# A change to a kernel

A Trainium2 kernel in Tile. Each change is traced through the code before it is run; then its result is given, and at the end why.

## The inputs

From the reference program:

~~~python
kernel_name = 'mk_conv_attn_hybrid_d4_conv_nchw96_39dfa1'
~~~

The reference program's inputs, by name, type and shape:

~~~text
x: float32 [16, 96, 56, 56]
L0_conv_w_pw1: float32 [576, 96]
L0_conv_bn1_g: float32 [576]
L0_conv_bn1_b: float32 [576]
L0_conv_bn1_m: float32 [576]
L0_conv_bn1_v: float32 [576]
L0_conv_w_dw: float32 [576, 1, 3, 3]
L0_conv_bnd_g: float32 [576]
L0_conv_bnd_b: float32 [576]
L0_conv_bnd_m: float32 [576]
L0_conv_bnd_v: float32 [576]
L0_conv_w_pw2: float32 [96, 576]
L0_conv_bn2_g: float32 [96]
L0_conv_bn2_b: float32 [96]
L0_conv_bn2_m: float32 [96]
L0_conv_bn2_v: float32 [96]
L0_conv_w_mask: float32 [1, 96]
L0_conv_b_mask: float32 [1]
L0_conv_w_sal: float32 [576, 96]
L0_conv_b_sal: float32 [576]
L1_conv_norm1_g: float32 [96]
L1_conv_norm1_b: float32 [96]
L1_conv_in_proj_w: float32 [192, 96]
L1_conv_conv_w: float32 [192, 1, 3, 3]
L1_conv_x_proj_w: float32 [4, 8, 192]
L1_conv_dt_projs_w: float32 [4, 192, 6]
L1_conv_dt_projs_b: float32 [4, 192]
L1_conv_A_logs: float32 [768, 1]
L1_conv_Ds: float32 [768]
L1_conv_out_norm_g: float32 [192]
L1_conv_out_norm_b: float32 [192]
L1_conv_out_proj_w: float32 [96, 192]
L1_conv_norm2_g: float32 [96]
L1_conv_norm2_b: float32 [96]
L1_conv_fc1_w: float32 [384, 96]
L1_conv_fc1_b: float32 [384]
L1_conv_fc2_w: float32 [96, 384]
L1_conv_fc2_b: float32 [96]
L2_attn_w1: float32 [192, 96]
L2_attn_bn1_gamma: float32 [192]
L2_attn_bn1_beta: float32 [192]
L2_attn_bn1_mean: float32 [192]
L2_attn_bn1_var: float32 [192]
L2_attn_r: float32 [192, 192]
L2_attn_i: float32 [192, 192]
L2_attn_rb: float32 [192]
L2_attn_ib: float32 [192]
L2_attn_w2: float32 [96, 192]
L2_attn_bn2_gamma: float32 [96]
L2_attn_bn2_beta: float32 [96]
L2_attn_bn2_mean: float32 [96]
L2_attn_bn2_var: float32 [96]
L2_ffn_W1: float32 [384, 96]
L2_ffn_b1: float32 [384]
L2_ffn_W2: float32 [96, 384]
L2_ffn_b2: float32 [96]
L3_attn_w1: float32 [192, 96]
L3_attn_bn1_gamma: float32 [192]
L3_attn_bn1_beta: float32 [192]
L3_attn_bn1_mean: float32 [192]
L3_attn_bn1_var: float32 [192]
L3_attn_r: float32 [192, 192]
L3_attn_i: float32 [192, 192]
L3_attn_rb: float32 [192]
L3_attn_ib: float32 [192]
L3_attn_w2: float32 [96, 192]
L3_attn_bn2_gamma: float32 [96]
L3_attn_bn2_beta: float32 [96]
L3_attn_bn2_mean: float32 [96]
L3_attn_bn2_var: float32 [96]
L3_ffn_W1: float32 [384, 96]
L3_ffn_b1: float32 [384]
L3_ffn_W2: float32 [96, 384]
L3_ffn_b2: float32 [96]
~~~

## The kernel

This version passes the check below. Parts that the changes do not touch are left out, as marked.

~~~python
# ... lines 1 to 3 stand in the diff
import concourse.tile as tile
from concourse import mybir
from concourse.masks import make_identity
F32 = mybir.dt.float32
F16 = mybir.dt.float16
F8 = mybir.dt.float8e5
AF = mybir.ActivationFunctionType
ALU = mybir.AluOpType
AX = mybir.AxisListType
PSUM = bass.MemoryType.PSUM
B, C, S = 16, 96, 56
L = S * S
HID, DIN, MLP, FF = 576, 192, 384, 384
HW = 192
R = 6
P = 128
T = 448
NT = L // T
ROWS = T // S
Q = 112
# ... lines 24 to 32 stand in the diff
    out = np.zeros((n * P,) + v.shape[1:], v.dtype)
    out[: v.shape[0]] = v
    return np.ascontiguousarray(np.moveaxis(out.reshape((n, P) + v.shape[1:]), 0, 1))
def by_scan(a):
    cols = []
    for f, s in ((0, 1), (2, 3)):
        cols += [a[f, :P], a[s, :P], np.concatenate([a[f, P:], a[s, P:]])]
    return np.ascontiguousarray(np.stack(cols, axis=1))
ROW = {0: 0, 2: 6, 1: 64, 3: 70}
ROW_BC = {0: 12, 2: 14, 1: 76, 3: 78}
ROW_ONE = 32
NROW = 80
TILES = [((0, P),), ((1, P),), ((0, 64), (1, 64)), ((2, P),), ((3, P),), ((2, 64), (3, 64))]
def packed(x):
    f = np.float32
    o = {"x": x["x"].reshape(B, C, L)}
    cat = np.concatenate
    def g(layer):
        return lambda name: np.asarray(x[f"{layer}_{name}"])
    w = g("L0_conv")
    o["l0_w1"] = w("w_pw1").T
    o["l0_w2"] = rows128(w("w_pw2").T, 5)
    o["l0_dw"] = rows128(w("w_dw").reshape(HID, 9), 5)
    bn = [w(f"{n}_{v}") for n in ("bn1", "bnd") for v in "gbmv"]
    o["l0_bn"] = np.moveaxis(rows128(np.stack(bn, 1), 5), 2, 1)
    o["l0_bn2"] = np.stack([w(f"bn2_{v}") for v in "gbmv"], 1)
    o["l0_mask"] = np.repeat(w("w_mask").T, C, 1)
    o["l0_bmask"] = np.repeat(w("b_mask")[None], C, 0)
    o["l0_sal"] = cat([w("w_sal").T, w("b_sal")[None]])
    w = g("L1_conv")
    o["l1_n1"] = np.stack([w("norm1_g"), w("norm1_b")], 1)
    o["l1_n2"] = np.stack([w("norm2_g"), w("norm2_b")], 1)
    o["l1_no"] = rows128(np.stack([w("out_norm_g"), w("out_norm_b")], 1), 2)
    o["l1_in"] = w("in_proj_w").T
    cw = w("conv_w").reshape(DIN, 3, 3)
    mixed = cat([cw[P:], cw[P:].transpose(0, 2, 1)])
    o["l1_cw"] = np.stack([cw[:P], mixed], 1).reshape(P, 2, 9)
    xp = w("x_proj_w")
    plain = np.zeros((DIN, 64), f)
    turned = np.zeros((DIN, 64), f)
    for k in range(4):
        to, base = (turned, 64) if k % 2 else (plain, 0)
        to[:, ROW[k] - base : ROW[k] - base + R] = xp[k, :R].T
        to[:, ROW_BC[k] - base : ROW_BC[k] - base + 2] = xp[k, R:].T
    o["l1_xp"] = np.stack([plain[:P], turned[:P]], 1)
    o["l1_xpm"] = cat([plain[P:], turned[P:]])
    wdt = np.zeros((NROW, 6, P), f)
    one = np.zeros((2, NROW, 6, P), f)
    for i, halves in enumerate(TILES):
        at = 0
        for k, n in halves:
            d = slice(0, P) if n == P else slice(P, DIN)
            cols = slice(at, at + n)
            wdt[ROW[k] : ROW[k] + R, i, cols] = w("dt_projs_w")[k, d].T
            wdt[ROW_ONE, i, cols] = w("dt_projs_b")[k, d]
            for j in range(2):
                one[j, ROW_BC[k] + j, i, cols] = 1.0
            at += n
    o["l1_dt"], o["k_b"], o["k_c"] = wdt, one[0], one[1]
    o["k_one"] = np.zeros((NROW, 1), f)
    o["k_one"][ROW_ONE] = 1.0
    o["l1_a"] = by_scan(w("A_logs").reshape(4, DIN))
    o["l1_d"] = rows128(w("Ds").reshape(4, DIN).T, 2)
    o["l1_out"] = rows128(w("out_proj_w").T, 2)
    o["l1_fc1"] = w("fc1_w").T
    o["l1_fc1b"] = rows128(w("fc1_b"), 3)
    o["l1_fc2"] = rows128(w("fc2_w").T, 3)
    o["l1_fc2b"] = w("fc2_b")[:, None]
# ... lines 101 to 132 stand in the diff
    return {k: np.ascontiguousarray(v if v.dtype == f else v.astype(f)) for k, v in o.items()}
class Phase:
    def __init__(self, ctx, tc, src, name):
        self.tc, self.nc, self.src = tc, tc.nc, src
        pool = lambda n, b, **k: ctx.enter_context(tc.tile_pool(name=f"{name}_{n}", bufs=b, **k))
        self.const, self.work, self.pool = pool("c", 1), pool("w", 2), pool
        self.dma_turn = 0
    def c(self, shape, name, dtype=F32):
        return self.const.tile(shape, dtype, tag=name, name=name)
    def dma(self, out, in_):
        self.dma_turn ^= 1
        (self.nc.sync if self.dma_turn else self.nc.gpsimd).dma_start(out, in_)
    def load(self, name):
        a = self.src[name]
        t = self.c(list(a.shape), name)
        self.dma(t, a)
        return t
    def loads(self, *names):
        return [self.load(n) for n in names]
    def folded_bn(self, gbmv, shape, name):
        nc = self.nc
        gm, b, m, v = gbmv
        half = self.c(shape, f"{name}_h")
        nc.vector.memset(half, -0.5)
        s, t = self.c(shape, f"{name}_s"), self.c(shape, f"{name}_t")
        nc.vector.tensor_scalar(t, v, EPS, None, ALU.add)
        nc.gpsimd.tensor_tensor(s, t, half, ALU.pow)
        nc.vector.tensor_tensor(s, s, gm, ALU.mult)
        nc.vector.tensor_tensor(t, m, s, ALU.mult)
        nc.vector.tensor_tensor(t, b, t, ALU.subtract)
        return s, t
    def norm_constants(self):
        nc = self.nc
        self.ident = self.c([P, P], "ident")
        make_identity(nc, self.ident)
        self.ones = self.c([Q, P], "ones")
        nc.vector.memset(self.ones, 1.0)
        self.nhalf = self.c([Q, NQ], "nhalf")
        nc.vector.memset(self.nhalf, -0.5)
    def norm(self, m, parts, outs, ps):
        nc = self.nc
        cm, inv = self.cmat[m], self.inv[m]
        sizes = [p.shape[0] for p in parts]
        cs, sqs = [], []
        for j, n in enumerate(sizes):
            pc = ps.tile([P, 512], F32, tag="ps", name="pc")
            for i, p in enumerate(parts):
                nc.tensor.matmul(
                    pc[:n, :T], cm[: sizes[i], i, P * j : P * j + n], p,
                    start=i == 0, stop=i == len(parts) - 1,
                )
            c = self.work.tile([P, T], F32, tag=f"ln_c{j}", name="ln_c")[:n]
            nc.scalar.copy(c, pc[:n, :T])
            sq = self.work.tile([P, T], F32, tag=f"ln_s{j}", name="ln_s")[:n]
            nc.scalar.activation(sq, pc[:n, :T], AF.Square)
            cs.append(c)
            sqs.append(sq)
        yield
        pv = ps.tile([P, 512], F32, tag="ps", name="pv")
        for q in range(NQ):
            for i, sq in enumerate(sqs):
                nc.tensor.matmul(
                    pv[:Q, q : q + 1], sq[:, Q * q : Q * q + Q], inv[: sizes[i]],
                    start=i == 0, stop=i == len(sqs) - 1,
                )
        v = self.work.tile([Q, NQ], F32, tag="ln_v", name="ln_v")
        nc.vector.tensor_scalar(v, pv[:Q, :NQ], EPS, None, ALU.add)
        r = self.work.tile([Q, NQ], F32, tag="ln_r", name="ln_r")
        nc.gpsimd.tensor_tensor(r, v, self.nhalf, ALU.pow)
        d = self.work.tile([Q, NQ, Q], F32, tag="ln_d", name="ln_d")
        nc.gpsimd.tensor_tensor(
            d,
            self.ident[:Q, :Q].unsqueeze(1).to_broadcast([Q, NQ, Q]),
            r.unsqueeze(2).to_broadcast([Q, NQ, Q]),
            ALU.mult,
        )
        yield
        n = max(sizes)
        pr = ps.tile([P, 512], F32, tag="ps", name="pr")
        nc.tensor.matmul(pr[:n, :T], self.ones[:, :n], d.rearrange("p q t -> p (q t)"), start=True, stop=True)
        for c, out, k in zip(cs, outs or cs, sizes, strict=True):
            narrow = {"saturate": False} if out.dtype == F8 else {}
            nc.vector.tensor_tensor(out, c, pr[:k, :T], ALU.mult, **narrow)
        return outs or cs
def together(*lanes):
    lanes = list(lanes)
    while lanes:
        lanes = [lane for lane in lanes if next(lane, lane) is not lane]
def image(ap):
    return ap.rearrange("c (h w) -> c h w", w=S)
def turned(ap):
    return ap.rearrange("c (h w) -> c w h", w=S)
def depthwise(nc, acc, padded, w):
    out = image(acc)
    for k in range(9):
        view = padded[:, k // 3 : k // 3 + S, k % 3 : k % 3 + S]
        if k == 0:
            nc.vector.tensor_scalar(out, view, w[:, 0:1], None, ALU.mult)
        else:
            nc.vector.scalar_tensor_tensor(out, view, w[:, k : k + 1], out, ALU.mult, ALU.add)
        yield
def padded_images(ph, n):
    tiles = []
    for i in range(n):
        t = ph.c([P, S + 2, S + 2], f"pad{i}")
        ph.nc.gpsimd.memset(t, 0.0)
        tiles.append(t)
    return tiles
def layer0(ctx, tc, src, dst):
    ph = Phase(ctx, tc, src, "l0")
    nc, work = ph.nc, ph.work
    ps = ph.pool("ps", 8, space=PSUM)
    xs, accs, outs = ph.pool("x", 3), ph.pool("acc", 8), ph.pool("o", 3)
    w1, w2, dw, bn, bn2, mask, bmask, sal = ph.loads(
        "l0_w1", "l0_w2", "l0_dw", "l0_bn", "l0_bn2", "l0_mask", "l0_bmask", "l0_sal"
    )
    s1, t1 = ph.folded_bn([bn[:, i] for i in range(4)], [P, 5], "bn1")
    sd, td = ph.folded_bn([bn[:, i] for i in range(4, 8)], [P, 5], "bnd")
    s2, t2 = ph.folded_bn([bn2[:, i : i + 1] for i in range(4)], [C, 1], "bn2")
    nmask = ph.c([C, 1], "nmask")
    nc.vector.tensor_scalar(nmask, bmask, -1.0, None, ALU.mult)
    ident, ones = ph.c([P, P], "ident"), ph.c([P, P], "ones")
    make_identity(nc, ident)
    nc.vector.memset(ones, 1.0)
    pads = padded_images(ph, 3)
    for b in range(B):
        x = xs.tile([C, L], F32, tag="x", name="x")
        nc.sync.dma_start(x, src["x"][b])
        total = work.tile([C, 1], F32, tag="total", name="total")
        nc.vector.tensor_reduce(total, x, AX.X, ALU.add)
        mean = work.tile([C + 1, 1], F32, tag="mean", name="mean")
        nc.vector.memset(mean, 1.0)
        nc.vector.tensor_scalar(mean[:C], total, 1.0 / L, None, ALU.mult)
        wide = work.tile([C + 1, P], F32, tag="wide", name="wide")
        nc.vector.tensor_scalar(wide, ones[: C + 1], mean, None, ALU.mult)
        row = work.tile([P, HID], F32, tag="row", name="row")
        for h in range(2):
            cols = slice(h * HID // 2, (h + 1) * HID // 2)
            p = ps.tile([P, 512], F32, tag="ps", name="p_sal")
            nc.tensor.matmul(p[:, : HID // 2], wide, sal[:, cols], start=True, stop=True)
            nc.scalar.activation(row[:, cols], p[:, : HID // 2], AF.Sigmoid)
        col = work.tile([P, 5], F32, tag="col", name="col")
        above = work.tile([P, 5], F32, tag="above", name="above")
        nc.vector.memset(above, 0.0)
        for j, n in enumerate(SIZES):
            own = work.tile([P, P], F32, tag="own", name="own")
# ... lines 279 to 282 left out
            more = work.tile([P, HID], F32, tag="more", name="more")
# ... lines 284 to 294 left out
        for j, n in enumerate(SIZES):
            pad = pads[(b * len(SIZES) + j) % len(pads)]
            for t in range(NT):
                p = ps.tile([P, 512], F32, tag="ps", name="p1")
                nc.tensor.matmul(p[:n, :T], w1[:, P * j : P * j + n], x[:, T * t : T * t + T], start=True, stop=True)
                nc.scalar.activation(
                    pad[:n, 1 + ROWS * t : 1 + ROWS * t + ROWS, 1 : 1 + S], image(p[:n, :T]), AF.Relu,
                    bias=t1[:n, j : j + 1], scale=s1[:n, j : j + 1],
# ... lines 303 to 307 left out
        for t in range(NT):
            cols = slice(T * t, T * t + T)
            p = ps.tile([P, 512], F32, tag="ps", name="p2")
# ... lines 311 to 314 left out
            pm = ps.tile([P, 512], F32, tag="ps", name="pm")
# ... lines 316 to 320 left out
def layer1(ctx, tc, src, given, dst):
    ph = Phase(ctx, tc, src, "l1")
    nc, work = ph.nc, ph.work
    ps, ps2 = ph.pool("ps", 4, space=PSUM), ph.pool("ps2", 4, space=PSUM)
# ... lines 325 to 329 left out
    ph.cmat = {m: ph.load(f"k_c{m}") for m in (C, DIN)}
    ph.inv = {m: ph.load(f"k_i{m}") for m in (C, DIN)}
    win, n1, n2, no, cw, xp, xpm, wdt, kb, kc, kone, alog, ds, wout, fc1, fc1b, fc2, fc2b = ph.loads(
# ... lines 333 to 336 left out
    p = ps.tile([P, 512], F32, tag="ps", name="p_b")
    nc.tensor.matmul(p[:, 0:1], win[:, :P], n1[:, 1:2], start=True, stop=True)
    for half in range(2):
# ... lines 340 to 343 left out
    p = ps.tile([P, 512], F32, tag="ps", name="p_b")
# ... lines 345 to 348 left out
    p = ps.tile([P, 512], F32, tag="ps", name="p_b")
# ... lines 350 to 361 left out
    def load(b):
        x = xs.tile([C, L], F32, tag="x", name="x")
        nc.sync.dma_start(x, given[b])
        return x
    def front(x, made):
        xn = big(us, C, "xn")
        for t in range(NT):
            cols = slice(T * t, T * t + T)
            yield from ph.norm(C, [x[:, cols]], [xn[:, cols]], ps2)
        for j in range(2):
            for t in range(NT):
                yield
                p = ps2.tile([P, 512], F32, tag="ps", name="p_in")
                if j == 0:
                    nc.tensor.matmul(p[:, :T], win[:, :P], xn[:, T * t : T * t + T], start=True, stop=True)
                else:
                    nc.tensor.matmul(p[:64, :T], win[:, P:], xn[:, T * t : T * t + T], start=True, stop=True)
                    nc.tensor.matmul(
                        p[64:, :T], win[:, P:], turned(xn)[:, ROWS * t : ROWS * t + ROWS], start=True, stop=True
                    )
                nc.scalar.activation(
                    pad[:, 1 + ROWS * t : 1 + ROWS * t + ROWS, 1 : 1 + S], image(p[:, :T]), AF.Identity,
                    bias=b_in[:, j : j + 1],
                )
            u = big(us, P, f"u{j}")
            yield from depthwise(nc, u, pad, cw[:, j])
            nc.scalar.activation(u, u, AF.Silu)
            made.append(u)
# ... lines 390 to 392 left out
        for t in range(NT):
            cols = slice(T * t, T * t + T)
            nc.gpsimd.tensor_copy(image(u0t[:, cols]), turned(u0)[:, ROWS * t : ROWS * t + ROWS])
            yield
            p = ps2.tile([P, 512], F32, tag="ps", name="p_x")
            nc.tensor.matmul(p[:64, :T], xp[:, 0], u0[:, cols], start=True, stop=False)
            nc.tensor.matmul(p[:64, :T], xpm[:64], um[:64, cols], start=False, stop=True)
            nc.tensor.matmul(p[64:NROW, :T], xp[:, 1, : NROW - 64], u0t[:, cols], start=True, stop=False)
            nc.tensor.matmul(p[64:NROW, :T], xpm[64:, : NROW - 64], um[64:, cols], start=False, stop=True)
            nc.scalar.activation(proj[:, cols], p[:NROW, :T], AF.Identity, bias=kone)
    def scanned(u0, um, u0t, proj):
        def steps(group, i):
            pds = []
            e, g = (steep.tile([P, 2, T], F32, tag=n, name=n) for n in ("e", "g"))
            for k, t in enumerate(group):
                pd = ps2.tile([P, 512], F32, tag="ps", name="pd")[:, :T]
                nc.tensor.matmul(pd, wdt[:, i], proj[:, T * t : T * t + T], start=True, stop=True)
                nc.scalar.activation(e[:, k], pd, AF.Abs)
                pds.append(pd)
            n = len(group)
            nc.scalar.activation(e[:, :n], e[:, :n], AF.Exp, scale=-1.0)
            nc.scalar.activation(g[:, :n], e[:, :n], AF.Ln, bias=1.0)
            return pds, e, g
        before = {}
        def scan(group, i, made):
            u, y, add = scans[i]
            back = i >= 3
            for k, t in enumerate(group):
                cols = slice(T * t, T * t + T)
                pd, e, g = made[0][k], made[1][:, k], made[2][:, k]
                one = chunk("one")
                nc.scalar.activation(one, e, AF.Identity, bias=1.0)
                nc.vector.scalar_tensor_tensor(g, one, -1.0, g, ALU.add, ALU.subtract)
                nc.gpsimd.tensor_tensor(e, e, g, ALU.subtract)
                dt = e
                nc.vector.scalar_tensor_tensor(dt, pd, 0.0, e, ALU.max, ALU.add)
                pb, pc = (ps.tile([P, 512], F32, tag="ps", name=n)[:, :T] for n in ("pb", "pcc"))
                for p, w in ((pb, kb), (pc, kc)):
                    nc.tensor.matmul(p, w[:, i], proj[:, cols], start=True, stop=True)
                a = chunk("a")
                nc.scalar.activation(a, dt, AF.Exp, scale=aneg[:, i : i + 1])
                bb = chunk("bb")
                nc.gpsimd.tensor_tensor(bb, dt, u[:, cols], ALU.mult)
                nc.vector.tensor_tensor(bb, bb, pb, ALU.mult)
                h = chunk("h")
                if back:
                    first = before[i][:, 0:1] if i in before else 0.0
                    nc.vector.tensor_tensor_scan(h[:, ::-1], a[:, ::-1], bb[:, ::-1], first, ALU.mult, ALU.add)
                else:
                    first = before[i][:, T - 1 : T] if i in before else 0.0
                    nc.vector.tensor_tensor_scan(h, a, bb, first, ALU.mult, ALU.add)
                before[i] = h
                if add:
                    hc = chunk("hc")
                    nc.vector.tensor_tensor(hc, h, pc, ALU.mult)
                    nc.gpsimd.tensor_tensor(y[:, cols], y[:, cols], hc, ALU.add)
                else:
                    nc.vector.tensor_tensor(y[:, cols], h, pc, ALU.mult)
# ... lines 451 to 453 left out
        for i in (1, 4, 0, 3, 2, 5):
            order = list(range(NT))[:: -1 if i >= 3 else 1]
            units += [(order[k : k + 2], i) for k in range(0, NT, 2)]
        made = steps(*units[0])
        for (group, i), after in zip(units, units[1:] + [None], strict=True):
            ahead = steps(*after) if after else None
            if i == 2 and 2 not in scans:
                nc.vector.scalar_tensor_tensor(y0, u0, dsum[:, 0:1], y0, ALU.mult, ALU.add)
                nc.gpsimd.tensor_tensor(image(y0), image(y0), turned(y0t), ALU.add)
                ym = big(ys, P, "ym")
                scans |= {2: (um, ym, False), 5: (um, ym, True)}
            scan(group, i, made)
            made = ahead
        y1 = ym[:64]
        nc.vector.scalar_tensor_tensor(y1, um[:64], dsum[:64, 1:2], y1, ALU.mult, ALU.add)
        other = big(ys, 64, "other")
        nc.scalar.copy(image(other), turned(ym[64:]))
        nc.gpsimd.tensor_tensor(y1, y1, other, ALU.add)
        return y0, y1
    def back(b, x, y0, y1, chunks, ps):
        for t in chunks:
            cols = slice(T * t, T * t + T)
            yn = yield from ph.norm(DIN, [y0[:, cols], y1[:, cols]], None, ps)
            yield
            p = ps.tile([P, 512], F32, tag="ps", name="p_o")
            for j, n in enumerate((P, 64)):
                nc.tensor.matmul(p[:C, :T], wout[:n, j], yn[j], start=j == 0, stop=j == 1)
            z = work.tile([C, T], F32, tag="z", name="z", bufs=3)
            nc.vector.scalar_tensor_tensor(z, p[:C, :T], b_out, x[:, cols], ALU.add, ALU.add)
            yield
            (zn,) = yield from ph.norm(C, [z], None, ps)
            yield
            hid = work.tile([P, 3, T], F32, tag="hid", name="hid")
            for j in range(3):
                p = ps.tile([P, 512], F32, tag="ps", name="p_f")
                nc.tensor.matmul(p[:, :T], fc1[:, P * j : P * j + P], zn, start=True, stop=True)
                nc.scalar.activation(hid[:, j], p[:, :T], AF.Gelu, bias=b_fc1[:, j : j + 1])
            yield
            p = ps.tile([P, 512], F32, tag="ps", name="p_g")
            for j in range(3):
                nc.tensor.matmul(p[:C, :T], fc2[:, j], hid[:, j], start=j == 0, stop=j == 2)
            nc.vector.scalar_tensor_tensor(z, p[:C, :T], fc2b, z, ALU.add, ALU.add)
            nc.gpsimd.tensor_tensor(z, z, x[:, cols], ALU.add)
            nc.sync.dma_start(dst[b][:, cols], z)
            yield
    x, made = load(0), []
    together(front(x, made))
    for b in range(B):
        later = load(b + 1) if b + 1 < B else None
        y0, y1 = scanned(*made)
        made = []
        together(
            back(b, x, y0, y1, range(0, NT, 2), ps), back(b, x, y0, y1, range(1, NT, 2), ps2),
# ... lines 507 to 667 stand in the diff
    nc = bacc.Bacc("TRN2", target_bir_lowering=False, num_devices=1)
    arrays = {f"in_{k}": v for k, v in packed(inputs).items()}
    src = {k[3:]: nc.dram_tensor(k, v.shape, F32, kind="ExternalInput").ap() for k, v in arrays.items()}
    out = nc.dram_tensor("out", (B, C, L), F32, kind="ExternalOutput").ap()
    between = [nc.dram_tensor(f"x{i}", (B, C, L), F32, kind="Internal").ap() for i in (1, 2)]
    for layer, ends in (
        (layer0, (between[0],)), (layer1, (between[0], between[1])), (layers23, (between[1], out)),
    ):
        with tile.TileContext(nc) as tc, ExitStack() as ctx:
            layer(ctx, tc, src, *ends)
    r = run_bass_kernel_spmd(nc, [arrays], core_ids=[0])
    return r.results[0]["out"].reshape(B, C, S, S)
~~~

## The check

Each version is built for the chip and then run in the instruction-level simulator with its race detector on. The run must end, and the outputs must be finite and agree with the reference within bounds. A version can fail by a data race, a semaphore race, a deadlock, NaN or inf, wrong values, a read of memory that it has not written, or a refusal by the build. The simulator fills memory that was never written with NaN and refuses most reads of bytes that still belong to an earlier tile. Tile gives a tile its slot at its first write; tiles of one tag take their slots in the order in which the code first writes them, while other ready work may be reordered; a deadlock over slots is found when the kernel is built.

## Change 1, to the kernel above

~~~diff
--- before.py
+++ after.py
@@ -1,3 +1,4 @@
+import heapq
 import numpy as np
 from contextlib import ExitStack
 import concourse.bass as bass
@@ -24,9 +25,8 @@
 NQ = T // Q
 EPS = 1e-5
 TOPK = 288
-G = 4
-NG = S // G
-DG = 8
+M = 28
+KH = 32
 SIZES = [128, 128, 128, 128, 64]
 def rows128(v, n):
     v = np.asarray(v)
@@ -101,32 +101,38 @@
     for i, n in enumerate((2, 3)):
         w = g(f"L{n}_attn")
         half = lambda v: np.moveaxis(v.reshape((2, C) + v.shape[1:]), 0, 1)
+        three = lambda v: np.moveaxis(cat([v, v]).reshape((3, P) + v.shape[1:]), 0, 1)
         o[f"a{i}_w1"] = half(w("w1"))
         o[f"a{i}_bn1"] = half(np.stack([w(f"bn1_{v}") for v in ("gamma", "beta", "mean", "var")], 1))
-        turn = [np.diagonal(w("r")), np.diagonal(w("i"))]
-        o[f"a{i}_z"] = np.repeat(np.stack(turn), S, 0)
-        o[f"a{i}_b"] = np.zeros((2 * S, HW), f)
-        o[f"a{i}_b"][0], o[f"a{i}_b"][S] = w("rb"), w("ib")
-        o[f"a{i}_w2"] = half(w("w2").T)
+        turn = [np.diagonal(w("r")), np.diagonal(w("i")), w("rb"), w("ib")]
+        o[f"a{i}_z"] = np.moveaxis(three(np.stack(turn, 1)), 2, 1)
+        o[f"a{i}_w2"] = three(w("w2").T).transpose(2, 1, 0)
         o[f"a{i}_bn2"] = np.stack([w(f"bn2_{v}") for v in ("gamma", "beta", "mean", "var")], 1)
         w = g(f"L{n}_ffn")
         o[f"f{i}_w1"] = w("W1").T
         o[f"f{i}_b1"] = rows128(w("b1"), 3)
         o[f"f{i}_w2"] = rows128(w("W2").T, 3)
-        o[f"f{i}_b2"] = w("b2")[:, None]
+        o[f"f{i}_b2"] = np.repeat(w("b2")[None], Q, 0)
     n = np.arange(S, dtype=np.float64)
     short = 2 * np.pi * np.outer(n, n) / S
-    long = 2 * np.pi / L * n[:, None, None] * (n[None, :, None] + S * n[None, None, :])
     def ahead(t):
         c, s = np.cos(t), np.sin(t)
         return cat([cat([c, -s], -1), cat([s, c], -1)], 0)
     def back(t):
         c, s = np.cos(t), np.sin(t)
         return cat([cat([c, s], -1), cat([-s, c], -1)], 0)
-    o["k_f1"] = ahead(short) / S
-    o["k_f2"] = ahead(long)
+    o["k_f2"] = ahead(short)
     o["k_f3"] = back(short)
-    o["k_f4"] = back(long)[:, :, :S] / S
+    f1, f4 = np.zeros((S, 2, M, 2, 2, KH)), np.zeros((2, 2, KH, M, S, 2))
+    k1 = np.arange(S // 2 + 1)
+    weight = np.where((k1 == 0) | (k1 == S // 2), 0.5, 1.0) / S
+    for j in range(2):
+        for m in range(M):
+            t = 2 * np.pi / L * np.outer(S * n + 28 * j + m, k1)
+            f1[:, j, m, j, 0, : len(k1)], f1[:, j, m, j, 1, : len(k1)] = np.cos(t) / S, -np.sin(t) / S
+            f4[j, 0, : len(k1), m, :, j] = (weight * np.cos(t)).T
+            f4[j, 1, : len(k1), m, :, j] = (-weight * np.sin(t)).T
+    o["k_f1"], o["k_f4"] = f1.reshape(Q, M, P), f4.reshape(P, M, Q)
     for m in (C, DIN):
         o[f"k_c{m}"] = rows128(np.eye(m) - 1.0 / m, -(-m // P))
         o[f"k_i{m}"] = np.full((P, 1), 1.0 / m)
@@ -507,161 +513,307 @@
             *([front(later, made)] if b + 1 < B else []),
         )
         x = later
+def in_order(*tasks):
+    heap, count, now = [], 0, 0.0
+    for t in tasks:
+        heapq.heappush(heap, (0.0, count, t, None))
+        count += 1
+    while heap:
+        ready, _, t, parent = heapq.heappop(heap)
+        now = max(now, ready)
+        got = next(t, None)
+        if got is None:
+            if parent is None:
+                continue
+            parent[1] -= 1
+            if parent[1]:
+                continue
+            t, parent, ready = parent[0], parent[2], now
+        elif isinstance(got, list):
+            up = [t, len(got), parent]
+            for child in got:
+                heapq.heappush(heap, (now, count, child, up))
+                count += 1
+            continue
+        else:
+            now += got[0]
+            ready = now + got[1]
+        heapq.heappush(heap, (ready, count, t, parent))
+        count += 1
 def layers23(ctx, tc, src, given, dst):
     ph = Phase(ctx, tc, src, "l2")
     nc, work = ph.nc, ph.work
-    ps = ph.pool("ps", 2, space=PSUM)
-    pairs = ph.pool("ps2", 3, space=PSUM)
+    pairs = ph.pool("ps2", 4, space=PSUM)
     ts, dram = ph.pool("t", 2), ph.pool("d", 2, space=bass.MemoryType.DRAM)
-    pair = lambda name: pairs.tile([P, 2, 512], F32, tag="ps2", name=name)
-    K2 = 2 * S
-    ph.norm_constants()
-    ph.cmat, ph.inv = {C: ph.load(f"k_c{C}")}, {C: ph.load(f"k_i{C}")}
+    pair = lambda name, cell=P: pairs.tile([P, 1024 // cell, cell], F32, tag="ps2", name=name)
+    ident = ph.c([P, P], "ident")
+    make_identity(nc, ident)
+    nhalf = ph.c([Q, 16], "nhalf")
+    nc.vector.memset(nhalf, -0.5)
     f1, f2, f3, f4 = ph.loads("k_f1", "k_f2", "k_f3", "k_f4")
     weights = []
+    stage, used = work.tile([P, L], F32, tag="x", name="stage", bufs=1), 0
+    def staged(shape, name=None):
+        nonlocal used
+        n = int(np.prod(shape[1:]))
+        a = stage[: shape[0], used : used + n]
+        used += n
+        if len(shape) == 3:
+            a = a.rearrange("p (j n) -> p j n", j=shape[1])
+        if name:
+            ph.dma(a, src[name])
+        return a
     for i in range(2):
-        w = {n: ph.load(f"{n[0]}{i}_{n[1:]}") for n in (
-            "aw1", "abn1", "az", "ab", "aw2", "abn2", "fw1", "fb1", "fw2", "fb2")}
+        w = {n: ph.load(f"{n[0]}{i}_{n[1:]}") for n in ("abn1", "az", "abn2", "fb1")}
+        for n in ("aw1", "aw2", "fw1", "fw2", "fb2"):
+            name = f"{n[0]}{i}_{n[1:]}"
+            w[n] = staged(src[name].shape, name)
         s, t = ph.folded_bn([w["abn1"][:, :, k] for k in range(4)], [C, 2], f"bn1_{i}")
-        wide = ph.c([C, 2, C + 1], f"wide{i}")
+        wide = staged([C, 2, C + 1])
+        mean = ph.c([C, 2], f"wmean{i}")
         first = ph.c([C + 1, HW], f"first{i}")
+        nc.vector.tensor_reduce(mean, w["aw1"], AX.X, ALU.add)
+        nc.vector.tensor_scalar(mean, mean, 1.0 / C, None, ALU.mult)
         for h in range(2):
-            nc.vector.tensor_scalar(wide[:, h, :C], w["aw1"][:, h], s[:, h : h + 1], None, ALU.mult)
+            nc.vector.tensor_scalar(
+                wide[:, h, :C], w["aw1"][:, h], mean[:, h : h + 1], s[:, h : h + 1], ALU.subtract, ALU.mult
+            )
             nc.vector.tensor_copy(wide[:, h, C:], t[:, h : h + 1])
-            p = ps.tile([P, 512], F32, tag="ps", name="p_w")
-            nc.tensor.transpose(p[: C + 1, :C], wide[:, h], ph.ident[:C, :C])
-            nc.vector.tensor_copy(first[:, C * h : C * h + C], p[: C + 1, :C])
+            p = pair("p_w")
+            nc.tensor.transpose(p[: C + 1, 0, :C], wide[:, h], ident[:C, :C])
+            nc.vector.tensor_copy(first[:, C * h : C * h + C], p[: C + 1, 0, :C])
         w["first"] = first
-        nc.vector.tensor_scalar(w["ab"], w["ab"], float(S), None, ALU.mult)
-        w["s2"], w["t2"] = ph.folded_bn([w["abn2"][:, k : k + 1] for k in range(4)], [C, 1], f"bn2_{i}")
+        w["az2"] = ph.c([P, 4, 3], f"az2_{i}")
+        nc.vector.tensor_scalar(w["az2"], w["az"], 2.0, None, ALU.mult)
+        s, t = ph.folded_bn([w["abn2"][:, k : k + 1] for k in range(4)], [C, 1], f"bn2_{i}")
+        nc.vector.tensor_scalar(w["aw2"], w["aw2"], s, None, ALU.mult)
+        w2 = ph.c([P, 3, C], f"w2_{i}")
+        for k in range(3):
+            p = pair("p_w")
+            nc.tensor.transpose(p[:, 0, :C], w["aw2"][:, k], ident[:C, :C])
+            nc.vector.tensor_copy(w2[:, k], p[:, 0, :C])
+        w["w2"] = w2
+        p = pair("p_w")
+        nc.tensor.transpose(p[:1, 0, :C], t, ident[:C, :C])
+        w["impulse"] = ph.c([1, C], f"impulse{i}")
+        nc.vector.tensor_scalar(w["impulse"], p[:1, 0, :C], 2.0 * S, None, ALU.mult)
         for n in ("fw1", "fw2", "fb1", "fb2"):
             q = ph.c(list(w[n].shape), f"{n}q{i}", F8)
             nc.vector.tensor_copy(q, w[n], saturate=False)
-            if n in ("fb1", "fb2"):
+            if n == "fb1":
+                nc.vector.tensor_copy(w[n], q)
+            elif n == "fb2":
+                w[n] = ph.c([Q, C], f"fb2h{i}", F16)
                 nc.vector.tensor_copy(w[n], q)
             else:
                 w[n] = q
         weights.append(w)
-    xns = []
-    for i in range(2):
-        xn = ph.c([C + 1, 2, L], f"xn{i}")
-        nc.gpsimd.memset(xn[C:], 1.0)
-        xns.append(xn)
-    def mixing(t, w, xn):
-        for c in range(NT):
-            cols = slice(T * c, T * c + T)
-            yield from ph.norm(C, [t[:, cols]], [xn[:C, 0, cols]], ps)
-            nc.scalar.copy(xn[:C, 1, cols], xn[:C, 0, cols])
-        flat = xn.rearrange("c two l -> c (two l)")
-        d1 = dram.tile([2, S, S, HW], F32, tag="d1", name="d1")
-        for c in range(S // DG):
-            y = work.tile([K2, DG, HW], F32, tag="y", name="y")
-            for q in range(DG // G):
-                n2 = DG * c + G * q
-                p = pair("p_a").rearrange("p two n -> p (two n)").rearrange("p (g n) -> p g n", g=G)
-                for j in range(G):
-                    tokens = flat[:, n2 + j : n2 + j + S * (K2 - 1) + 1 : S]
-                    nc.tensor.matmul(p[:K2, j, :HW], tokens, w["first"], start=True, stop=True)
-                g = work.tile([K2, G, HW], F32, tag="g", name="g")
+    GROUPS = [[(0, 8), (8, 8)], [(16, 8), (24, 4)]]
+    def stats(t, m0, n):
+        x = t[:, m0 : m0 + n, :C]
+        small = lambda name: work.tile([Q, 16], F32, tag=name, name=name, bufs=3)[:, :n]
+        s1, s2, v, r = small("s1"), small("s2"), small("v"), small("r")
+        sq = work.tile([Q, 16, C], F32, tag="xn", name="sq")[:, :n]
+        nc.scalar.activation(sq, x, AF.Square)
+        nc.vector.tensor_reduce(s1, x, AX.X, ALU.add)
+        nc.vector.tensor_scalar(s1, s1, 1.0 / C, None, ALU.mult)
+        nc.vector.tensor_reduce(s2, sq, AX.X, ALU.add)
+        nc.vector.scalar_tensor_tensor(v, s1, -1.0, s1, ALU.mult, ALU.mult)
+        nc.vector.scalar_tensor_tensor(v, s2, 1.0 / C, v, ALU.mult, ALU.add)
+        nc.vector.tensor_scalar(v, v, EPS, None, ALU.add)
+        nc.gpsimd.tensor_tensor(r, v, nhalf[:, :n], ALU.pow)
+        return s1, v, r
+    def first_half(t, w, d1, half):
+        groups = GROUPS[half]
+        base, n = groups[0][0], sum(g[1] for g in groups)
+        _, v, r = stats(t, base, n)
+        nc.vector.tensor_tensor(t[:, base : base + n, C], v, r, ALU.mult)
+        yield 0.0, 7.0
+        for m0, k in groups:
+            p = pair("p_t")
+            for j in range(k):
+                nc.tensor.transpose(p[: C + 1, j, :Q], t[:, m0 + j], ident[:Q, :Q])
+            xt = work.tile([C + 1, 8, Q], F32, tag="xt", name="xt")
+            nc.scalar.copy(xt[:, :k], p[: C + 1, :k, :Q])
+            yield 0.9, 1.5
+            for at in range(0, k, 4):
+                p = pair("p_a", 256)
+                for j in range(4):
+                    nc.tensor.matmul(p[:Q, j, :HW], xt[:, at + j], w["first"], start=True, stop=True)
+                h = work.tile([Q, 4, HW], F32, tag="h", name="h")
                 nc.vector.scalar_tensor_tensor(
-                    g, p[:K2, :, :HW], 0.0, w["az"].unsqueeze(1).to_broadcast([K2, G, HW]), ALU.max, ALU.mult
+                    h, p[:Q, :, :HW], 0.0,
+                    r[:, m0 - base + at : m0 - base + at + 4].unsqueeze(2).to_broadcast([Q, 4, HW]),
+                    ALU.max, ALU.mult,
                 )
-                if n2 == 0:
-                    nc.vector.tensor_tensor(g[:, 0], g[:, 0], w["ab"], ALU.add)
-                yield
-                p = pair("p_1")
+                yield 1.4, 1.5
+                p = pair("p_1", 256)
+                for j in range(4):
+                    nc.tensor.matmul(p[:, j, :HW], f1[:, m0 + at + j], h[:, j], start=True, stop=True)
+                y = work.tile([P, 4, HW], F32, tag="y", name="y", bufs=3)
+                nc.scalar.copy(y, p[:, :, :HW])
                 for j in range(2):
+                    n2 = M * j + m0 + at
+                    nc.sync.dma_start(d1[:, n2 : n2 + 4], y[64 * j : 64 * j + 64])
+                yield 1.4, 0.0
+    def middle(w, d1, d2):
+        zs = []
+        for half in range(2):
+            z = work.tile([Q, 16, HW], F32, tag="z", name="z")
+            for ri in range(2):
+                at = KH * ri + 16 * half
+                nc.sync.dma_start(z[S * ri : S * ri + S], d1[at : at + 16].rearrange("k n c -> n k c"))
+            zs.append(z)
+        yield 0.0, 8.0
+        rd, idg, rb, ib = (w["az"][:, k] for k in range(4))
+        rd2, rb2 = w["az2"][:, 0], w["az2"][:, 2]
+        for half, z in enumerate(zs):
+            flat = z.rearrange("p k c -> p (k c)")
+            gs = []
+            for k in range(3):
+                col = slice(k, k + 1)
+                p = pair("p_2")
+                for q in range(8):
                     nc.tensor.matmul(
-                        p[:K2, j, : 2 * HW], f1, g[:, 2 * j : 2 * j + 2].rearrange("p g c -> p (g c)"),
-                        start=True, stop=True,
+                        p[:, q, :Q], flat[:, P * (3 * q + k) : P * (3 * q + k) + P], f2, start=True, stop=True
                     )
-                nc.scalar.copy(
-                    y[:, G * q : G * q + G].rearrange("p (two g) c -> p two (g c)", two=2), p[:K2, :, : 2 * HW]
-                )
-                yield
-            for ri in range(2):
-                nc.sync.dma_start(d1[ri, :, DG * c : DG * c + DG], y[S * ri : S * ri + S])
-        d2 = dram.tile([S, 2, S, HW], F32, tag="d2", name="d2")
-        for c in range(S // DG):
-            z = work.tile([K2, DG, HW], F32, tag="z", name="z", bufs=3)
-            for ri in range(2):
-                nc.sync.dma_start(z[S * ri : S * ri + S], d1[ri, DG * c : DG * c + DG].rearrange("k n c -> n k c"))
-            y = work.tile([K2, DG, HW], F32, tag="y", name="y2")
-            for q in range(DG // G):
-                p = pair("p_2").rearrange("p two n -> p (two n)").rearrange("p (g n) -> p g n", g=G)
-                for j in range(G):
-                    nc.tensor.matmul(p[:K2, j, :HW], f2[:, DG * c + G * q + j], z[:, G * q + j], start=True, stop=True)
-                v = work.tile([K2, G, HW], F32, tag="g", name="v")
-                nc.vector.tensor_scalar(v, p[:K2, :, :HW], 0.0, None, ALU.max)
-                yield
-                p = pair("p_3")
-                for j in range(2):
+                xr, xi = p[:, :, :S], p[:, :, S:Q]
+                tmp = lambda n: work.tile([P, 8, S], F32, tag=n, name=n)
+                a, c, s3, s4 = tmp("na"), tmp("nc"), tmp("n3"), tmp("n4")
+                g = work.tile([P, 8, Q], F32, tag="gg", name="gg", bufs=5)
+                gr, gi = g[:, :, :S], g[:, :, S:]
+                nc.scalar.activation(c, xr, AF.Identity, bias=ib[:, col], scale=idg[:, col])
+                nc.scalar.activation(gr, xi, AF.Abs, scale=idg[:, col])
+                nc.scalar.activation(a, xr, AF.Relu, bias=rb2[:, col], scale=rd2[:, col])
+                nc.vector.scalar_tensor_tensor(s4, xi, rd[:, col], c, ALU.mult, ALU.subtract)
+                nc.vector.scalar_tensor_tensor(s3, xi, rd[:, col], c, ALU.mult, ALU.add)
+                nc.scalar.activation(s4, s4, AF.Relu, scale=-1.0)
+                nc.vector.scalar_tensor_tensor(gr, xr, rd[:, col], gr, ALU.mult, ALU.add)
+                nc.vector.scalar_tensor_tensor(gr, gr, rb[:, col], a, ALU.add, ALU.max)
+                nc.vector.scalar_tensor_tensor(gi, s3, 0.0, s4, ALU.max, ALU.subtract)
+                gs.append(g)
+                yield 1.9, 0.5 if k < 2 else 4.0
+            for at in range(0, 8, 4):
+                p = pair("p_v")
+                for k in range(8):
+                    u = at + k // 2
+                    out = p[:Q, k, :C]
+                    if k % 2 == 0:
+                        nc.tensor.matmul(out, gs[0][:, u], w["w2"][:, 0], start=True, stop=False)
+                        nc.tensor.matmul(out, gs[1][:64, u], w["w2"][:64, 1], start=False, stop=True)
+                    else:
+                        nc.tensor.matmul(out, gs[1][64:, u], w["w2"][64:, 1], start=True, stop=False)
+                        nc.tensor.matmul(out, gs[2][:, u], w["w2"][:, 2], start=False, stop=True)
+                v = work.tile([Q, 8, C], F32, tag="vv", name="vv")
+                nc.scalar.copy(v, p[:Q, :, :C])
+                if half == 0 and at == 0:
+                    nc.vector.tensor_tensor(v[:1, 0], v[:1, 0], w["impulse"], ALU.add)
+                yield 3.2, 1.5
+                p = pair("p_u")
+                for k in range(2):
                     nc.tensor.matmul(
-                        p[:K2, j, : 2 * HW], f3, v[:, 2 * j : 2 * j + 2].rearrange("p g c -> p (g c)"),
-                        start=True, stop=True,
+                        p[:Q, 4 * k : 4 * k + 4, :C], f3, v[:, 4 * k : 4 * k + 4], start=True, stop=True
                     )
-                nc.scalar.copy(
-                    y[:, G * q : G * q + G].rearrange("p (two g) c -> p two (g c)", two=2), p[:K2, :, : 2 * HW]
-                )
-                yield
-            for ri in range(2):
-                nc.sync.dma_start(d2[:, ri, DG * c : DG * c + DG], y[S * ri : S * ri + S])
-        for c in range(S // DG):
-            z = work.tile([K2, DG, HW], F32, tag="z", name="z2", bufs=3)
-            for ri in range(2):
-                nc.sync.dma_start(z[S * ri : S * ri + S], d2[DG * c : DG * c + DG, ri].rearrange("n k c -> k n c"))
+                o = work.tile([Q, 8, C], F32, tag="uu", name="uu")
+                nc.scalar.copy(o, p[:Q, :, :C])
+                for ri in range(2):
+                    k1 = KH * ri + 16 * half + 2 * at
+                    nc.sync.dma_start(d2[:, k1 : k1 + 8], o[S * ri : S * ri + S])
+                yield 1.3, 0.0
+    def second_half(t, w, d2, half):
+        groups = GROUPS[half]
+        base, n = groups[0][0], sum(g[1] for g in groups)
+        zs = []
+        for m0, k in groups:
+            z = work.tile([P, 8, C], F32, tag="z4", name="z4", bufs=4)
+            for j in range(2):
+                n2 = M * j + m0
+                nc.sync.dma_start(z[64 * j : 64 * j + 64, :k], d2[n2 : n2 + k].rearrange("n k c -> k n c"))
+            zs.append(z)
+        yield 0.0, 6.0
+        for (m0, k), z in zip(groups, zs):
             p = pair("p_4")
-            for j in range(DG):
-                for h in range(2):
+            for j in range(k):
+                nc.tensor.matmul(p[:Q, j, :C], f4[:, m0 + j], z[:, j], start=True, stop=True)
+            own = t[:, m0 : m0 + k, :C]
+            nc.vector.tensor_tensor(own, own, p[:Q, :k, :C], ALU.add)
+            yield 0.2 * k, 1.0
+        mean, _, r = stats(t, base, n)
+        yield 0.0, 7.0
+        xn = work.tile([Q, 16, C], F32, tag="xn", name="xn")
+        for j in range(n):
+            nc.vector.tensor_scalar(
+                xn[:, j], t[:, base + j, :C], mean[:, j : j + 1], r[:, j : j + 1], ALU.subtract, ALU.mult
+            )
+        yield 0.0, 2.0
+        for m0, k in groups:
+            p = pair("p_t")
+            for j in range(k):
+                nc.tensor.transpose(p[:C, j, :Q], xn[:, m0 - base + j], ident[:Q, :Q])
+            xq = work.tile([C, 2, 4 * Q], F8, tag="xq", name="xq")
+            nc.scalar.copy(xq.rearrange("c b (g q) -> c (b g) q", q=Q)[:, :k], p[:C, :k, :Q], saturate=False)
+            yield 0.9, 1.5
+            y = work.tile([P, 3, 2, 4 * Q], F16, tag="y16", name="y16")
+            for j in range(3):
+                p = pair("p_f", 512)
+                for b in range(k // 4):
                     nc.tensor.matmul(
-                        p[:C, h, S * j : S * j + S], z[:, j, C * h : C * h + C], f4[:, DG * c + j],
-                        start=True, stop=True,
+                        p[:, b, : 4 * Q], w["fw1"][:, P * j : P * j + P], xq[:, b], start=True, stop=True
                     )
-            y = work.tile([C, 2, T], F32, tag="yc", name="yc")
-            nc.vector.tensor_copy(y, p[:C, :, :T])
-            yield
-            p = ps.tile([P, 512], F32, tag="ps", name="p_5")
-            for h in range(2):
-                nc.tensor.matmul(p[:C, :T], w["aw2"][:, h], y[:, h], start=h == 0, stop=h == 1)
-            o = work.tile([C, DG, S], F32, tag="o", name="o")
-            nc.scalar.activation(o, image(p[:C, :T]), AF.Identity, bias=w["t2"], scale=w["s2"])
-            own = turned(t)[:, DG * c : DG * c + DG]
-            nc.gpsimd.tensor_tensor(own, own, o, ALU.add)
-            yield
-    def ffn(t, w):
-        for c in range(NT):
-            cols = slice(T * c, T * c + T)
-            xq = work.tile([C, T], F8, tag="xq", name="xq")
-            yield from ph.norm(C, [t[:, cols]], [xq], ps)
-            yield
-            y = work.tile([P, 3, T], F16, tag="y16", name="y16")
-            for j in range(3):
-                p = ps.tile([P, 512], F32, tag="ps", name="p_f")
-                nc.tensor.matmul(p[:, :T], w["fw1"][:, P * j : P * j + P], xq, start=True, stop=True)
-                nc.scalar.copy(y[:, j], p[:, :T])
-                nc.vector.tensor_scalar(y[:, j], y[:, j], w["fb1"][:, j : j + 1], 0.0, ALU.add, ALU.max)
-            h = work.tile([P, 3, T], F8, tag="h8", name="h8")
-            nc.vector.tensor_copy(h, y, saturate=False)
-            yield
-            p = ps.tile([P, 512], F32, tag="ps", name="p_g")
-            for j in range(3):
-                nc.tensor.matmul(p[:C, :T], w["fw2"][:, j], h[:, j], start=j == 0, stop=j == 2)
-            o = work.tile([C, T], F16, tag="o16", name="o16")
-            nc.scalar.copy(o, p[:C, :T])
-            nc.vector.tensor_scalar(o, o, w["fb2"], None, ALU.add)
-            nc.gpsimd.tensor_tensor(t[:, cols], t[:, cols], o, ALU.add)
-            yield
-    def lane(images, xn, wait):
-        for _ in range(wait):
-            yield
+                own = y[:, j, : k // 4]
+                nc.scalar.copy(own, p[:, : k // 4, : 4 * Q])
+                nc.vector.tensor_scalar(own, own, w["fb1"][:, j : j + 1], 0.0, ALU.add, ALU.max)
+                yield 0.5, 0.3
+            h = work.tile([P, 3, 2, 4 * Q], F8, tag="h8", name="h8")
+            nc.vector.tensor_copy(h[:, :, : k // 4], y[:, :, : k // 4], saturate=False)
+            yield 0.0, 3.0
+            p = pair("p_g")
+            flat = h.rearrange("p j b q -> p j (b q)")
+            for j in range(k):
+                for i in range(3):
+                    nc.tensor.matmul(
+                        p[:Q, j, :C], flat[:, i, Q * j : Q * j + Q], w["fw2"][:, i], start=i == 0, stop=i == 2
+                    )
+            o = work.tile([Q, 8, C], F16, tag="o16", name="o16")[:, :k]
+            nc.scalar.copy(o, p[:Q, :k, :C])
+            nc.vector.tensor_tensor(o, o, w["fb2"].unsqueeze(1).to_broadcast([Q, k, C]), ALU.add)
+            own = t[:, m0 : m0 + k, :C]
+            nc.vector.tensor_tensor(own, own, o, ALU.add)
+            yield 0.2 * k, 2.0
+    def begun(x, t):
+        for m0, k in GROUPS[0] + GROUPS[1]:
+            p = pair("p_x")
+            for j in range(k):
+                nc.tensor.transpose(p[:Q, j, :C], x[:, m0 + j :: M], ident[:C, :C])
+            nc.scalar.copy(t[:, m0 : m0 + k, :C], p[:Q, :k, :C])
+            yield 0.9, 0.5
+    def ended(t, x):
+        for m0, k in GROUPS[0] + GROUPS[1]:
+            p = pair("p_x")
+            for j in range(k):
+                nc.tensor.transpose(p[:C, j, :Q], t[:, m0 + j, :C], ident[:Q, :Q])
+            out = x.rearrange("c (q m) -> c m q", m=M)[:, m0 : m0 + k]
+            nc.scalar.copy(out, p[:C, :k, :Q])
+            yield 0.9, 0.5
+    def lane(images, wait):
+        yield 0.0, wait
         for b in images:
-            t = ts.tile([C, L], F32, tag="t", name="t")
-            nc.sync.dma_start(t, given[b])
-            for w in weights:
-                yield from mixing(t, w, xn)
-                yield from ffn(t, w)
-            nc.sync.dma_start(dst[b], t)
-    together(lane(range(0, B, 2), xns[0], 0), lane(range(1, B, 2), xns[1], 64))
+            x = work.tile([P, L], F32, tag="x", name="x", bufs=1)[:C]
+            nc.sync.dma_start(x, given[b])
+            t = ts.tile([Q, M, C + 1], F32, tag="t", name="t")
+            yield from begun(x, t)
+            for i, w in enumerate(weights):
+                d1 = dram.tile([2 * KH, S, HW], F32, tag="d1", name="d1")
+                d2 = dram.tile([S, 2 * KH, C], F32, tag="d2", name="d2")
+                yield [first_half(t, w, d1, h) for h in range(2)]
+                yield 0.0, 4.0
+                yield from middle(w, d1, d2)
+                yield 0.0, 4.0
+                yield [second_half(t, w, d2, h) for h in range(2)]
+            x = work.tile([P, L], F32, tag="x", name="x", bufs=1)[:C]
+            yield from ended(t, x)
+            nc.sync.dma_start(dst[b], x)
+    in_order(lane(range(0, B, 2), 0.0), lane(range(1, B, 2), 60.0))
 def kernel(**inputs):
     import concourse.bacc as bacc
     from concourse.bass_utils import run_bass_kernel_spmd
~~~

### Trace

1. Hunks in order.
- `import heapq`.
- `G, NG, DG` give way to `M = 28`, `KH = 32`.
- `packed`: `a_z` [128,4,3], `a_w2` [96,3,128], `f_b2` [112,96], `k_f1` [112,28,128], `k_f2` and `k_f3` [112,112], `k_f4` [128,28,112].
- `in_order`: a heap that fixes the emission order.
- `layers23` set-up: PSUM tag `ps2` with 4 slots of 2 banks; weights staged in tag `x` (bufs 1).
- `stats`, `first_half`, `middle`, `second_half`, `begun`, `ended`, `lane`: new tags; `t` [112,28,97], `d1` [64,56,192], `d2` [56,64,96].

2. PSUM takes 4 × 4 KiB = 16 KiB, all 8 banks. With `cell=128`, cells 0-3 lie in bank 0 and cells 4-7 in bank 1. The widest outputs are 448 columns (`p_f`) and 4 × 96 (`p_u`), each inside one bank.

3. Does SBUF fit? Bytes per partition:
- Work: x 12544, four small tags 768, xn 12288, xt 7168, h 6144, y 9216, z 24576, na/nc/n3/n4 14336, gg 17920, vv 6144, uu 6144, z4 12288, xq 1792, y16 10752, h8 5376, o16 3072. Sum 150528.
- `t`: 2 × 10880 = 21760.
- Shared constants: 512 + 64 + 14336 + 896 + 12544 = 28352.
- Per layer, with small tiles rounded up to multiples of 32 bytes: 3744, twice 7488.
- Total 208128 against about 212992 usable, so about 4.8 KB is spare.

4. `staged`: 192 + 384 + 384 + 288 + 96 + 194 = 1538 columns per layer, 3076 ≤ 3136 in all. `aw1`, `aw2`, `fw1`, `fw2` and `fb2` are each turned into a constant tile (`first`, `w2`, `q`, `fb2h`) during set-up. The lanes read no staged view, so `stage` frees the slot for the first `x`.

5. First reads.
- `begun` writes `t[:, :, :C]` over cells 0-27.
- Column 96 is written by `tensor_tensor(t[:, base : base + n, C], v, r, ...)` before `transpose(..., t[:, m0 + j], ...)` reads it.
- `d1` receives n2 = 28j + 0..27, all 64 rows.
- `d2` receives k1 = 32ri + {0, 8, 16, 24}, eight each, which covers 0..63.
- In the last group k = 4, and `xq`, `y`, `h`, `o` are written and read only for block 0.
Every byte read has a writer. GpSimd touches only `r`, `v` and `nhalf` in SBUF, and each VectorE instruction has at most one PSUM tensor input. The Trainium skill does not say whether `nc.scalar.copy` accepts `saturate`.

6. Values.
- Partition q = 2·n1 + j and cell m hold token 56·n1 + 28j + m, which matches `x[:, m0 + j :: M]` and `f1.reshape(Q, M, P)`.
- Centred weights give W(x − mean), and `v * r` is the standard deviation, so relu(p)·r equals relu(W·xn + t).
- Chunk 3q + k of the 3072 columns covers k1 = 2q and 2q + 1, matching `three(cat([v, v]))`.
- The real part relu(a+b) + relu(a−b) equals max(a + |b|, relu(2a)), which is `gr`.
- The imaginary part relu(rd·xi + c) − relu(c − rd·xi) is `gi`.
- The weight 0.5 at k1 = 0 and 28 undoes the double count, and the impulse gives 2S·t × 0.5/S = t.
- Rows k1 = 29..31 hold finite values and meet zeros in `f4`.
The algebra agrees with the removed code.

7. Can slots deadlock? The risk is one lane's `ps2` tile, earlier in code order, needing a slot that the other lane frees only after a later `ps2` tile. The busy costs are 23.2 for the first halves, 29.4 for `middle` and 20.8 for the second halves.
- Lane A is in `middle` from about 40 to 102. Lane B starts `begun` at about 62, when `x` is long free.
- B finishes its first halves near 113 and loads `z` near 117, after A's last `p_2` at about 79.
- B's `middle` runs from about 125 to 175 against A's second halves and next first halves. A's next `middle` begins near 214.
The lanes run in opposite phase, so `z` (2 slots) and `gg` (5 slots) serve one `middle` at a time. A fourth `r` can arise near 190, but its first dependent `p_t` comes at least 9 units later, while the oldest `r` belongs to a first half that is near its end. Later images were not run by hand, so drift leaves a small chance of a cycle.

8. PE writes into `p_v`. The tile is `pair("p_v")` with `out = p[:Q, k, :C]`, partitions 0-111, 96 fp32 columns. Run at `at = 0`:
- k = 0, cell 0, bank 0: `matmul(out, gs[0][:, u], w["w2"][:, 0], start=True)`, rows 0-127.
- k = 0: `matmul(out, gs[1][:64, u], w["w2"][:64, 1], stop=True)`, rows 0-63.
- k = 1, cell 1, bank 0: `matmul(out, gs[1][64:, u], w["w2"][64:, 1], start=True)`, rows 64-127.
- k = 1: `matmul(out, gs[2][:, u], ...)`, rows 0-127.
The second and third matmuls are neighbours on TensorE. Both contract over 64 rows, one from partition 0 and one from partition 64, so they are different row tiles of one tiling mode. Both write bank 0 on all four quadrants.

9. What keeps that pair apart? The Trainium skill, "TensorE: Matmul & The Clock Gate", states that matmuls in distinct row groups run concurrently, starting a few nanoseconds apart. Ordered start and end do not exclude overlap. The Trainium skill, "PSUM — Partial Sum Buffer", states that different row tiles may not access one bank at once, that software must synchronise them, and that such a pair raised the collision error at four or more fp32 columns. Tile gives two TensorE instructions queue order only. Both cells belong to one tile, and the code places no other instruction or wait between them. The pair recurs at k = 2/3 in bank 0 and at 4/5 and 6/7 in bank 1, on every trip. This is a bank conflict in the first `middle` of image 0.

10. Compare `p_x` in `layer1`. `xpm[:64]` writes partitions 0-63, a 128-row matmul follows, and `xpm[64:]` writes partitions 64-79. Those are different quadrants with a full matmul between them, so that code gives step 9 no cover.

11. Remaining PSUM places.
- `p_g` groups finish (`stop=i == 2`) before the next `start` clears the bank's bits.
- `p_a`, `p_1`, `p_2`, `p_4` and the transposes all start at partition 0, which is one row tile.
- ScalarE and VectorE both read `p_2`; Tile serialises two engines on one bank.
- `d1` and `d2` are pool tiles, so their DMAs are ordered by Tile.

12. Weighing. Space, coverage and algebra hold. A slot deadlock would be met first, at build, but the traced part of the emission order does not produce one. The row-tile pair in `p_v` is present on every schedule and is reached early in `layers23`. The forecast is a PSUM bank conflict between the `gs[1][:64]` and `gs[1][64:]` matmuls.

Verdict before the run: it fails with a data race (chance of passing: 27 in 100).

### Result

The version failed with a data race.

~~~text
PsumBankConflict: PSUM bank conflict (core 0): PE WRITE(p_v_45706) and the earlier PE WRITE(p_v_45706) both use PSUM bank 6, partitions 0-31, and nothing orders them: the earlier instruction is PE instruction #7945 and engine PE is only synchronized with PE instructions through #7932. PSUM collision: two Tensor Engine matmuls from different row tiles (stationary operands at SBUF partitions 0 and 64, tiling mode 64x128) write the same PSUM bank quadrant (partitions 0-111 and 0-111) without ordering. The PE array runs different row tiles of one tiling mode concurrently; on trn2 this is NRT error 1004 (PSUM_COLLISION) at 4 or more fp32 columns per matmul and silently wrong sums at 1-2 columns.
Prior Instruction I-45708 :  PE Matmult wait:S[DVE_45205]>=92 out=[dt.float32@p_v_45706_set:[[1024, 112], [1, 96]]] in=[dt.float32@w2_0_45289_set+96:[[288, 64], [1, 96]], dt.float32@gg_45650_set:[[896, 64], [1, 112]]] start_tensor_calc=False stop_tensor_calc=True tile_size=(64, 128) tile_position=(0, 0) 
Current Instruction I-45709 :  PE Matmult out=[dt.float32@p_v_45706_set+128:[[1024, 112], [1, 96]]] in=[dt.float32@w2_0_45289_set+18528:[[288, 64], [1, 96]], dt.float32@gg_45650_set+57344:[[896, 64], [1, 112]]] start_tensor_calc=True stop_tensor_calc=False tile_size=(64, 128) tile_position=(64, 0) 
~~~

## Trying a fix

Steps 8 and 9 found it: I-45708 is the `gs[1][:64]` matmul into cell 0, I-45709 the `gs[1][64:]` one into cell 1 (`+128`), both in bank 6. A repair can keep those row tiles in separate banks; `p_v` already owns two.

~~~diff
--- before.py
+++ after.py
@@ -698,5 +698,5 @@
                 for k in range(8):
                     u = at + k // 2
-                    out = p[:Q, k, :C]
+                    out = p[:Q, 4 * (k % 2) + k // 2, :C]
                     if k % 2 == 0:
                         nc.tensor.matmul(out, gs[0][:, u], w["w2"][:, 0], start=True, stop=False)
@@ -706,5 +706,6 @@
                         nc.tensor.matmul(out, gs[2][:, u], w["w2"][:, 2], start=False, stop=True)
                 v = work.tile([Q, 8, C], F32, tag="vv", name="vv")
-                nc.scalar.copy(v, p[:Q, :, :C])
+                for k in range(2):
+                    nc.scalar.copy(v[:, k::2], p[:Q, 4 * k : 4 * k + 4, :C])
                 if half == 0 and at == 0:
                     nc.vector.tensor_tensor(v[:1, 0], v[:1, 0], w["impulse"], ALU.add)
~~~

Even `k` now fills cells 0-3 in one bank with row tile 0, odd `k` cells 4-7 in the other with row tile 64; full-height matmuls surround them as before. Two strided copies restore the order of `v`, and cell 0 still receives the impulse. No space is added. The extra ScalarE copy may shift the schedule. The greater risk is a later wrong value or race, since the run stopped at the first `middle`. Chance of passing: 79 in 100.

The patched version passed the check.

The run confirms the cause and the patch, though not on a chip. The patch cures the fault: the halves remain neighbours on TensorE but write separate banks, and no wait is added. It gives up only the single evacuation of `p_v`, now two copies; the change is otherwise whole. "The run stopped at the first `middle`" is likely, but the message names no image. The code shows no other place to mend.

## Why change 1 failed

The rule stands in the message and in the Trainium skill, "PSUM — Partial Sum Buffer": different row tiles of one tiling mode must not write one bank quadrant unsynchronised, and disjoint columns do not help. Before the change, the contractions in `layers23` took 96, 97, 112 or 128 rows from partition 0, so no second row tile existed there.

A chip would be harmed: at 96 fp32 columns both sources give error 1004 (not run on a chip).

The trace in hindsight. The trace's forecast was right, and steps 8 and 9 decided it. One statement is false: step 5, "GpSimd touches only `r`, `v` and `nhalf`". `folded_bn` also runs `nc.gpsimd.tensor_tensor(s, t, half, ALU.pow)`, and `ph.dma` issues every second load from GpSimd; none of these touches PSUM. The build went through, which settles space, `saturate` on `nc.scalar.copy`, and the slot deadlock that step 7 traced only for the first images. The patched version's pass bears out the algebra of step 6. "First `middle` of image 0" is likely; the message names no image.

To carry over. When a change splits a contraction into matmuls on different row tiles, such as 64-row ones from SBUF partitions 0 and 64, work out the bank and quadrants of each output cell and look at the neighbours on TensorE. Two such row tiles of one tiling mode must write different banks or quadrants, or be ordered by more than their place in the queue, since different columns of one bank quadrant still collide.
